# A change to a kernel

A Trainium2 kernel in raw Bass. Each change is traced through the code before it is run; then its result is given, and at the end why.

## The inputs

From the reference program:

~~~python
kernel_name = 'mk_adaln_ffn_d2_seqx_r8_6ee376'
~~~

The reference program's inputs, by name, type and shape:

~~~text
x: float32 [32, 128, 128]
fside_BxS_0: float32 [32, 128]
cond_1024: float32 [32, 128]
L0_cond_coeffs: float32 [3, 3, 3]
L0_ffn_Wg: float32 [128, 8]
L0_ffn_bg: float32 [8]
L0_ffn_W1: float32 [8, 128, 256]
L0_ffn_b1: float32 [8, 256]
L0_ffn_W2: float32 [8, 256, 128]
L0_ffn_b2: float32 [8, 128]
L1_cond_Wx: float32 [128, 128]
L1_cond_Wh: float32 [128, 128]
L1_cond_b: float32 [128]
L1_ffn_ln_scale: float32 [128]
L1_ffn_ln_bias: float32 [128]
L1_ffn_gate_w: float32 [8, 128]
L1_ffn_Wg: float32 [8, 128, 256]
L1_ffn_Wu: float32 [8, 128, 256]
L1_ffn_Wd: float32 [8, 256, 128]
L1_ffn_sWg: float32 [128, 256]
L1_ffn_sWu: float32 [128, 256]
L1_ffn_sWd: float32 [256, 128]
~~~

## The kernel

This version passes the check below. Parts that the changes do not touch are left out, as marked.

~~~python
from contextlib import ExitStack
import concourse.bass as bass
from concourse import mybir
ALU = mybir.AluOpType
ACT = mybir.ActivationFunctionType
F32 = mybir.dt.float32
F32R = mybir.dt.float32r
I32 = mybir.dt.int32
U32 = mybir.dt.uint32
AX_X = mybir.AxisListType.X
P = 128
B, T, D = 32, 128, 128
E, HID, TOPK = 8, 256, 2
NC = HID // P
STEPS = 16
BLK = STEPS * B
TOK = T * B
NB = TOK // BLK
NT = BLK // P
# ... lines 20 to 28 left out
LATE = tuple(range(SPLIT, NB))
# ... lines 30 to 33 left out
ALL_SLOTS, FULL_SLOTS = TOPK * TOK // P + E - 1, (16, 40)
assert all(full <= TOPK * blocks * BLK // P - (E - 1) for full, blocks in zip(FULL_SLOTS, (GROUPS[CUT][-1] + 1, SPLIT)))
SLOTS = tuple(n for full in FULL_SLOTS for n in (full, ALL_SLOTS - full))
SEGMENTS = E, 2 * E, E, 2 * E
DONE = tuple(TOPK * blocks * BLK // P + E - 1 for blocks in (GROUPS[CUT][-1] + 1, SPLIT))
FIRST_SLOT = tuple(part * FULL_SLOTS[layer] for layer in range(2) for part in range(2))
SHARED_SLOTS = len(LATE) * NT
READ = 4
# ... lines 42 to 45 left out
ROW = D + 2
# ... lines 47 to 50 left out
STATE_RING, SILU_RING, ACT_RING, WEIGHT_RING, WEIGHTS_AHEAD = 4, 3, 4, 4, 2
CONSTS = {}
for _name, _size in (("ident", P), ("tri", P), ("ones", P), ("center", P), ("ramp", E), ("region", E), ("ids", TOK // P * TOPK),
                     ("dest", max(LAYER_SLOTS)), ("full", TOK // P), ("whole", TOK // P), ("upto", 4 * E * E), ("slot", max(WIDE)), ("power", GT), ("pad", ROW)):
    CONSTS[_name] = slice(sum(s.stop - s.start for s in CONSTS.values()),
# ... lines 56 to 65 left out
def scatter_step(m):
    dense = m - (SPLIT - 2) * NT * TOPK
    return (LAG + 1) * STEPS + 3 + 2 * m if dense < 0 else STEPS * (NB - 1) + 1 + 3 * dense // 2
# ... lines 69 to 71 left out
LOADED_TOGETHER = range(2, NB, 2)
# ... lines 73 to 88 left out
SUM_FROM = 60
HALF_SUMS = -(-(ALL_SLOTS - SUM_FROM) // 4) * 4
FIRST_OUT = 2
def sums_until(n):
    return n + 1 + min(n + 1, HALF_SUMS // 4)
# ... lines 94 to 97 left out
LATE_LOGITS = b_use(NB - 1) + 1
# ... lines 99 to 104 left out
def group_of(n):
    return next((g, blocks.index(n)) for g, blocks in enumerate(GROUPS) if n in blocks)
# ... lines 107 to 109 left out
    return sum(NT if layer else tiles_of(0, m) for m in range(n) if m % (2 + layer) == q)
class Chain:
    def __init__(self, eng, sem):
        self.eng, self.sem, self.n = eng, sem, 0
    def __call__(self, ins):
        self.n += 1
        ins.then_inc(self.sem, 1)
        self.eng.wait_ge(self.sem, self.n)
def constant_tables():
# ... lines 119 to 123 left out
    c[:, CONSTS["center"]] = np.eye(P) - 1.0 / D
# ... lines 125 to 127 left out
    c[:, CONSTS["ids"]] = t // NT * BLK + p * NT + t % NT + k * TOK
# ... lines 129 to 136 left out
def build(nc, consts, x, fside_BxS_0, cond_1024, L0_cond_coeffs, L0_ffn_Wg, L0_ffn_bg, L0_ffn_W1, L0_ffn_b1,
          L0_ffn_W2, L0_ffn_b2, L1_cond_Wx, L1_cond_Wh, L1_cond_b, L1_ffn_ln_scale, L1_ffn_ln_bias,
          L1_ffn_gate_w, L1_ffn_Wg, L1_ffn_Wu, L1_ffn_Wd, L1_ffn_sWg, L1_ffn_sWu, L1_ffn_sWd, out):
    regions = [nc.dram_tensor(f"regions{k}", (PAD_ROWS + P, ROW), F32, kind="Internal").ap() for k in range(2)]
    results = [nc.dram_tensor(f"results{k}", (TOPK * TOK + LAYER_SLOTS[k] * P, D), F32, kind="Internal").ap() for k in range(2)]
    with ExitStack() as ctx:
        def sb(name, shape, dt=F32):
            return ctx.enter_context(nc.sbuf_tensor(name, shape, dt))
        def sem(name):
            return ctx.enter_context(nc.semaphore(name))
        def by_layer(name):
            return [sem(f"{name}{k}") for k in range(2)]
        def by_part(name):
            return [sem(f"{name}{k}") for k in range(4)]
        def carve(buf, *shapes):
            at = 0
            for shape in shapes:
                size = 1
                for s in shape:
                    size *= s
                part, at = buf[:, at:at + size], at + size
                if len(shape) == 2:
                    part = part.rearrange("p (a b) -> p a b", a=shape[0])
                elif len(shape) == 4:
                    part = part.rearrange("p (a b c d) -> p a b c d", a=shape[0], b=shape[1], c=shape[2])
                yield part
        banks = ctx.enter_context(nc.psum_tensor("banks", [P, 8, BLK], F32))
        poly_ps = [banks[:, k, :] for k in (0, 1, 2, 3, 5)]
        turn_x_ps, bank_c, bank_b = banks[:, 6, :], banks[:, 4, :], banks[:, 7, :]
        param_ps, logit_ps = bank_b[:, 2 * P:3 * P], bank_b[:, P:2 * P]
        gate1_ps = banks[:, 3, 0:2 * E]
        pair_ps, acc, rnn_ps = banks[:, 0:2, :], banks[:, 2:4, :], banks[:, 5:7, :]
        turned_ps = banks[:, 4:6, :]
        def up_of(layer, q):
            return banks[:, q % 2, :] if layer else banks[:, q % 2, 0:HID]
        def result_of(layer, q):
            return banks[:, 2 + q % 2 if layer else (3, 7)[q % 2], 0:D]
        def turned_of(layer, r):
            return banks[:, 4 + r % 2, 0:P] if layer else banks[:, 2, 0:P]
        act_turned_ps = banks[:, 6:8, :]
        most_ps = bank_b[:, 3 * P:3 * P + E]
        count_ps = banks[:, 0, 0:E], bank_c[:, 2 * P:2 * P + E], turned_ps[:, RANKS_ROW % 2, 2 * P:2 * P + E]
        def rank_ps(layer, n):
            return bank_b if layer == 0 else turned_ps[:, RANKS_ROW % 2, :] if n == LAST_ROUND else bank_c
        first_w = sb("first_w", [P, 3 * NT * TOPK * ROW + 7 * BLK])
        w1, w2, b2 = (first_w[:, k * E * HID:k * E * HID + (HID, HID, D)[k] * E] for k in range(3))
        wgu, wd = sb("wgu", [P, E * 2 * HID]), sb("wd", [P, E * HID])
        wgu_hi, wgu_lo = sb("wgu_hi", [P, E * 2 * HID], F32R), sb("wgu_lo", [P, E * 2 * HID], F32R)
        sw_raw = sb("sw_raw", [P, 3 * HID])
        last_logits = sb("last_logits", [P, GT * E])
        wx, wh = sb("wx", [P, P]), sb("wh", [P, P])
        wgate0, gate_b0 = sb("wgate0", [P, E]), sb("gate_b0", [P, E])
        gate_b1, wgate1, wgate1c = sb("gate_b1", [P, E]), sb("wgate1", [P, E]), sb("wgate1c", [P, E])
        prow, pcol, lnb_tile = sb("prow", [P, P]), sb("pcol", [P, P]), sb("lnb_tile", [P, P])
        const_sb = sb("const_sb", [P, CONST_COLS])
        const = {k: const_sb[:, s] for k, s in CONSTS.items()}
        ident = const["ident"]
        coef, xpow = sb("coef", [96, 9]), sb("xpow", [96, D])
        ypow, scond, delta = sb("ypow", [96, 2, T]), sb("scond", [96, 3, T]), sb("delta", [96, B])
        hT, base = sb("hT", [P, (NB + 1) * BLK]), sb("base", [P, NB, BLK])
        parts_buf = sb("parts", [P, NB * TOPK * BLK])
        parts = parts_buf.rearrange("p (n k t) -> p n k t", n=NB, k=TOPK)
        sfac_buf, xT, hrow0 = carve(parts_buf, (3, BLK), (2, BLK), (2, GT, TOPK, ROW))
        sfac = sfac_buf[0:96, :, :]
        stream = sb("stream", [P, 3 * BLK])
        x1T, zt, z = (stream[:, k * BLK:(k + 1) * BLK] for k in range(3))
        hrow1, silu_out, gated, work = carve(first_w, (3, NT, TOPK, ROW), (2, BLK), (2, BLK), (1, 3 * BLK))
        def temporaries(d):
            buf = work[:, 0, :] if d >= 2 else parts_buf if d else stream[:, :]
            return carve(buf, (SEGMENTS[d], TOK // P), (SEGMENTS[d], SEGMENTS[d]), (WIDE[d], SEGMENTS[d]), (3, WIDE[d]))
# ... lines 207 to 215 left out
        ids = const["ids"].rearrange("p (n t k) -> p n t k", n=NB, k=TOPK)
# ... lines 217 to 220 left out
        before = [sb(f"before{q}", [P, GT, E]) for q in range(2)]
# ... lines 222 to 226 left out
        silu_row, act_row, act_col = (sb(name, [P, size, HID]) for name, size in (
            ("silu_row", SILU_RING), ("act_row", ACT_RING), ("act_col", ACT_RING)))
        y_row = sb("y_row", [P, OUT_RING, D])
        y_dest = sb("y_dest", [P, OUT_RING], U32)
        state0, slot_w1 = sb("state0", [P, STATE_RING, P]), sb("slot_w1", [P, WEIGHT_RING, HID])
        (consts_in, params_in, cond_in, w1_in, w2_in, bias_in, wgu_in, wd_in, shared_in, small_in, rnn_w_in,
         parts0_in, y_out) = [
            sem(s) for s in ("consts_in", "params_in", "cond_in", "w1_in", "w2_in", "bias_in", "wgu_in", "wd_in", "shared_in",
                             "small_in", "rnn_w_in", "parts0_in", "y_out")]
        x_in = [sem(f"x_in{n}") for n in range(NB)]
        (cleared, sfac_ready, params_turned, pcol_copied, pcol_ready, gate1_ready, gate1_taken) = [
            sem(s) for s in ("cleared", "sfac_ready", "params_turned", "pcol_copied", "pcol_ready", "gate1_ready", "gate1_taken")]
        (x_turned, x_copied, poly_ready, poly_taken, z_ready, z_turned, z_copied, logits_ready) = [
            sem(s) for s in ("x_turned", "x_copied", "poly_ready", "poly_taken", "z_ready", "z_turned", "z_copied", "logits_ready")]
        rank_ready, rank_taken = by_layer("rank_ready"), by_layer("rank_taken")
        d_ready, th_ready, chosen_ready, gates_ready, pos_ready = [
            by_layer(s) for s in ("d_ready", "th_ready", "chosen_ready", "gates_ready", "pos_ready")]
        ends_ready, table_ready, pads_done = [by_part(s) for s in ("ends_ready", "table_ready", "pads_done")]
        sums_ready, most_counted, most_taken, counted = [sem(s) for s in ("sums_ready", "most_counted", "most_taken", "counted")]
        count_taken = sem("count_taken")
        scattered = [[[sem(f"scattered{k}{q}{pick}") for pick in range(TOPK)] for q in range(2 + k)] for k in range(2)]
        (x1_ready, x1_turned, x1_copied, rnn_ready, h_done, b_ready, b_free, var_ready, rstd_ready) = [
            sem(s) for s in ("x1_ready", "x1_turned", "x1_copied", "rnn_ready", "h_done", "b_ready", "b_free", "var_ready", "rstd_ready")]
        (pair_ready, silu_done, prod_done, down1_done, base_done, wgu_cast, wgu_split, high_ready, slot_silu) = [
            sem(s) for s in ("pair_ready", "silu_done", "prod_done", "down1_done", "base_done", "wgu_cast", "wgu_split", "high_ready", "slot_silu")]
        weight_ready, act_turned, act_copied = sem("weight_ready"), sem("act_turned"), sem("act_copied")
        turned, state_ready, up_ready, slot_act, result_ready, y_ready = [
            by_layer(s) for s in ("turned", "state_ready", "up_ready", "slot_act", "result_ready", "y_ready")]
        one_added, summed, half_added = sem("one_added"), sem("summed"), sem("half_added")
        rows_in = [sem(f"rows_in{s}") for s in range(ROWS_RING)]
        results_out = [sem(f"results_out{s}") for s in range(OUT_MARKS)]
        parts1_in = [sem(f"parts1_in{n}") for n in range(NB)]
        dve_chain, scatter_go = sem("dve_chain"), sem("scatter_go")
        def next_blocks(g):
            return GROUPS[g + 1] if g + 1 < NG else ()
        def hcols(n, off=0, size=BLK):
            return bass.ds((n + 1) * BLK + off, size)
        def counted_after(layer, n):
            return layer and {SPLIT - 1: 1, LAST_ROUND: 2}.get(n)
        def table_values(eng, d, at, count, most):
            return nc.values_load_multi_w_load_instructions(
                tables[d][0:1, bass.ds(at, count)], engines=[eng.engine], min_val=0, max_val=most,
                skip_runtime_bounds_check_because="the vector engine clamped the table's values")[1]
        def shared(w, part, c):
            return w[:, part * HID + c * P:part * HID + (c + 1) * P]
        x_quarters = x.rearrange("b (n q r) d -> q b n (r d)", n=NB, q=4)
        y_quarters = out.rearrange("b (n q r) d -> q b n (r d)", n=NB, q=4)
        result_rows = [r[0:TOPK * TOK, :].rearrange("(k n p r) d -> n p k (r d)", k=TOPK, n=NB, r=NT) for r in results]
        block = ctx.enter_context(nc.Block())
        @block.sync
        def _(sp):
            def load_x(first, blocks):
                for q in range(4):
                    sp.dma_start(base[q * B:(q + 1) * B, first:first + blocks, :], x_quarters[q][:, first:first + blocks, :]).then_inc(
                        x_in[first], 16)
            def finish_regions(d):
                sp.wait_ge(ends_ready[d], 1)
                for row in table_values(sp, d, PADS_AT_COL[d], E, PAD_ROWS - P):
                    sp.dma_start(regions[d // 2][bass.ds(row, P), :], const["pad"]).then_inc(pads_done[d], 16)
            def slot_rows(d, middle=lambda: None, beside=lambda r: None):
                layer, start = d // 2, FIRST_SLOT[d]
                sp.wait_ge(table_ready[d], 1)
                for j in range(SLOTS[d]):
                    if j % READ == 0:
                        first_rows = table_values(sp, d, ROWS_AT_COL[d] + j, READ, PAD_ROWS)
                    if j == 0:
                        sent_until = (CUT + 1, NG, SPLIT, NB)[d]
                        for q, sent in enumerate(scattered[layer]):
                            for pick in range(TOPK):
                                sp.wait_ge(sent[pick], 16 * tiles_on(layer, q, sent_until))
                        if d % 2:
                            sp.wait_ge(pads_done[d], 16 * (E + 1))
                    r = start + j
                    if r >= ROWS_RING:
                        sp.wait_ge(y_ready[layer], layer * SHARED_SLOTS + r - ROWS_RING + 1)
                    beside(r)
                    s = r % ROWS_RING
                    sp.dma_start(rows[layer][:, s, :], regions[layer][bass.ds(first_rows[j % READ], P), :]).then_inc(rows_in[s], 16)
                    if j == PADS_AT[layer]:
                        middle()
            def results_landed(layer, count):
                for s in range(OUT_MARKS):
                    sp.wait_ge(results_out[s], 16 * (earlier(layer, s, OUT_MARKS) + ring_uses(s, OUT_MARKS, count)))
            def load_parts(n):
                sp.dma_start(parts[:, n, :, :], result_rows[1][n]).then_inc(parts1_in[n], 16)
            def load_weights():
                sp.dma_start(w1.rearrange("p (e h) -> p e h", e=E), L0_ffn_W1.rearrange("e d h -> d e h")).then_inc(w1_in, 16)
                for c in range(NC):
                    sp.dma_start(w2.rearrange("p (e c d) -> p e c d", c=NC, d=D)[:, :, c, :],
                                  L0_ffn_W2[:, c * P:(c + 1) * P, :].rearrange("e h d -> h e d")).then_inc(w2_in, 16)
                sp.dma_start(b2, L0_ffn_b2.rearrange("e d -> (e d)").partition_broadcast(P)).then_inc(bias_in, 16)
                sp.dma_start(sw_raw[:, 0:HID], L1_ffn_sWg).then_inc(shared_in, 16)
                sp.dma_start(sw_raw[:, HID:2 * HID], L1_ffn_sWu).then_inc(shared_in, 16)
                sp.dma_start(sw_raw[:, 2 * HID:].rearrange("p (c d) -> p c d", c=NC), L1_ffn_sWd.rearrange("(c h) d -> h c d", c=NC)).then_inc(shared_in, 16)
                wgu_v = wgu.rearrange("p (e g h) -> p e g h", e=E, g=2)
                sp.dma_start(wgu_v[:, :, 0, :], L1_ffn_Wg.rearrange("e d h -> d e h")).then_inc(wgu_in, 16)
                sp.dma_start(wgu_v[:, :, 1, :], L1_ffn_Wu.rearrange("e d h -> d e h")).then_inc(wgu_in, 16)
                for c in range(NC):
                    sp.dma_start(wd.rearrange("p (e c d) -> p e c d", c=NC, d=D)[:, :, c, :],
                                  L1_ffn_Wd[:, c * P:(c + 1) * P, :].rearrange("e h d -> h e d")).then_inc(wd_in, 16)
                sp.dma_start(wx[:, :], L1_cond_Wx).then_inc(rnn_w_in, 16)
                sp.dma_start(wh[:, :], L1_cond_Wh).then_inc(rnn_w_in, 16)
            sp.dma_start(const_sb[:, :], consts).then_inc(consts_in, 16)
            sp.dma_start(xpow[B:, :], fside_BxS_0.unsqueeze(0).to_broadcast([2, B, D])).then_inc(cond_in, 16)
            load_x(0, 1)
            sp.wait_ge(cleared, 1)
            sp.dma_start(prow[ROW_H0:ROW_H0 + B, :], cond_1024).then_inc(params_in, 16)
            sp.dma_start(prow[ROW_GATE:ROW_GATE + E, :], L1_ffn_gate_w).then_inc(params_in, 16)
            for row, v in ((ROW_LNS, L1_ffn_ln_scale), (ROW_LNB, L1_ffn_ln_bias), (ROW_CB, L1_cond_b)):
                sp.dma_start(prow[row:row + 1, :], v.rearrange("(o d) -> o d", o=1)).then_inc(params_in, 16)
            sp.dma_start(prow[ROW_B1:ROW_B1 + NC * E, :], L0_ffn_b1.rearrange("e (c h) -> (e c) h", c=NC)).then_inc(params_in, 16)
            sp.dma_start(wgate0[:, :], L0_ffn_Wg).then_inc(small_in, 16)
            sp.dma_start(gate_b0[:, :], L0_ffn_bg.rearrange("(o e) -> o e", o=1).partition_broadcast(P).squeeze(1)).then_inc(small_in, 16)
            load_x(1, 1)
            for first in LOADED_TOGETHER:
                load_x(first, 2)
# ... lines 343 to 347 left out
            def load_parts0(n):
# ... lines 349 to 352 left out
                sp.dma_start(parts[:, n, :, :], result_rows[0][n]).then_inc(parts0_in, 16)
# ... lines 354 to 358 left out
            for n in range(len(LOAD_AT), NB):
# ... lines 360 to 366 left out
            for n in range(FIRST_OUT):
                sp.wait_ge(summed, sums_until(n))
                for q in range(4):
                    sp.dma_start(y_quarters[q][:, n, :], base[q * B:(q + 1) * B, n, :]).then_inc(y_out, 16)
            results_landed(1, LAYER_SLOTS[1])
            for n in range(SPLIT, NB):
                load_parts(n)
            for n in range(FIRST_OUT, NB):
                sp.wait_ge(summed, sums_until(n))
                for q in (2, 3):
                    sp.dma_start(y_quarters[q][:, n, :], base[q * B:(q + 1) * B, n, :]).then_inc(y_out, 16)
            sp.wait_ge(y_out, NB * 4 * 16)
        @block.gpsimd
        def _(pool):
# ... lines 381 to 417 left out
            def split_wgu(e):
                pool.wait_ge(wgu_cast, e + 1)
                cols_e = slice(e * 2 * HID, (e + 1) * 2 * HID)
# ... lines 421 to 439 left out
            for i in range(LAG, NB):
# ... lines 441 to 450 left out
            for r in range(LAYER_SLOTS[1]):
                for i, at in enumerate(SCATTER_AT):
# ... lines 453 to 456 left out
        def _(act):
# ... lines 458 to 466 left out
            def copy_z(n):
# ... lines 468 to 473 left out
                nc.scalar.copy(dst[:, :, :, D + 1:D + 2].squeeze(3), ids[:, n, :, :])
                for k in range(TOPK):
                    ins = nc.scalar.copy(hrow0[:, g % 2, part * NT:(part + 1) * NT, k, 0:D], src)
                ins.then_inc(z_copied, 1)
            def router_tanh(layer, n):
                act.wait_ge(d_ready[layer], n + 1)
                part = slice(0, tiles_of(layer, n))
                nc.scalar.activation(rt["th"][:, part, :], rt["d"][:, part, :], ACT.Tanh,
                                     scale=0.5 / (TEMP if layer == 0 else 1.0)).then_inc(th_ready[layer], 1)
            def cast_wgu(e):
                cols_e = slice(e * 2 * HID, (e + 1) * 2 * HID)
                nc.scalar.copy(wgu_hi[:, cols_e], wgu[:, cols_e]).then_inc(wgu_cast, 1)
            def copy_turned0(j):
# ... lines 487 to 489 left out
                nc.scalar.copy(state0[:, j % STATE_RING, :], turned_of(0, j)).then_inc(state_ready[0], 1)
            def gelu(j, e):
# ... lines 492 to 494 left out
                for c in range(NC):
                    chunk = slice(c * P, (c + 1) * P)
                    ins = nc.scalar.activation(act_col[:, j % ACT_RING, chunk], up_of(0, j)[:, chunk], ACT.Gelu,
                                               bias=pcol[:, bass.ds(e * NC + ROW_B1 + c, 1)])
                ins.then_inc(slot_act[0], 1)
            def copy_act(q):
# ... lines 501 to 503 left out
                nc.scalar.copy(act_col[:, q % ACT_RING, :], act_turned_ps[:, q % 2, 0:HID]).then_inc(act_copied, 1)
# ... lines 505 to 537 left out
            def copy_rows(n, k):
# ... lines 539 to 545 left out
                ins = nc.scalar.copy(hrow1[:, n % 3, :, k, 0:D], bank_b.rearrange("p (t d) -> p t d", t=NT))
                if k == TOPK - 1:
                    ins.then_inc(b_free, 1)
# ... lines 549 to 554 left out
            def stream_body(i, p):
                n, ahead = i - LAG, i + 1 < NB
# ... lines 557 to 578 left out
            def slot_silu_of(q):
# ... lines 580 to 582 left out
                nc.scalar.activation(silu_row[:, q % SILU_RING, :], up_of(1, q)[:, 0:HID], ACT.Silu).then_inc(slot_silu, 1)
# ... lines 584 to 625 left out
            for i in range(LAG, NB):
                stream_body(i, i % 2)
            slots1()
            for n in range(FIRST_OUT, NB):
                act.wait_ge(summed, sums_until(n))
                for q in (0, 1):
                    act.dma_start(y_quarters[q][:, n, :], base[q * B:(q + 1) * B, n, :]).then_inc(y_out, 16)
        @block.vector
        def _(dve):
# ... lines 635 to 652 left out
            def condition(n):
# ... lines 654 to 660 left out
                dve.tensor_tensor(zt, p1, zt, ALU.add).then_inc(poly_taken, 1)
# ... lines 662 to 666 left out
                dve.tensor_tensor(z, p0, zt, ALU.add).then_inc(z_ready, 1)
# ... lines 668 to 673 left out
            def logits0(g):
                dve.wait_ge(logits_ready, GROUPS[g][-1] + 1)
                tiles = tiles_of(0, g)
                link(dve.tensor_tensor(rt["logit"][:, 0:tiles, :], logit_ps[:, 0:tiles * E].rearrange("p (t e) -> p t e", e=E),
                                       per_expert(gate_b0, tiles), ALU.add))
            def variance1(n):
# ... lines 680 to 682 left out
                for k, (m, t) in enumerate(tiles):
                    ins = dve.bn_stats(stats[:, k, :], hrow1[:, m % 3, t, 0, 0:D])
                link(ins)
                for k in range(len(tiles)):
                    ins = dve.bn_aggr(moments[:, k, :], stats[:, k, :])
                link(ins)
                dve.tensor_scalar(var[:, 0:len(tiles)], moments[:, 0:len(tiles), 1:2].squeeze(2), LN_EPS, None, ALU.add).then_inc(var_ready, 1)
            def logits1(n):
# ... lines 691 to 701 left out
                link(dve.tensor_tensor(logit, logit, per_expert(gate_b1, tiles), ALU.add))
            def choose_one(layer, n):
# ... lines 704 to 711 left out
                link(dve.scalar_tensor_tensor(out=d2, in0=one1, scalar=NEG, in1=d, op0=ALU.mult, op1=ALU.add))
                dve.tensor_reduce(m2, d2, AX_X, ALU.max).then_inc(d_ready[layer], 1)
                dve.wait_ge(d_ready[layer], n + 1)
            def choose_two(layer, n):
# ... lines 716 to 722 left out
                if layer == 0:
                    dve.tensor_tensor(mask[:, 0:tiles, :], one1, two, ALU.add).then_inc(chosen_ready[0], 1)
                else:
                    link(dve.tensor_tensor(mask[:, 0:tiles, :], one1, two, ALU.add))
                    now, after = before[n % 2], before[1 - n % 2]
                    for t in range(tiles - 1):
                        link(dve.tensor_tensor(now[:, t + 1, :], now[:, t, :], mask[:, t, :], ALU.add))
                    dve.tensor_tensor(after[:, 0, :], now[:, tiles - 1, :], mask[:, tiles - 1, :], ALU.add).then_inc(chosen_ready[1], 1)
# ... lines 731 to 734 left out
            def gate_values(layer, n):
# ... lines 736 to 739 left out
                link(dve.tensor_scalar(den, th, -1.0, 1.0, ALU.mult, ALU.add))
                dve.reciprocal(den, den)
                link(dve.tensor_scalar(num, th, 1.0, None, ALU.add))
                link(dve.tensor_tensor(e, num, den, ALU.mult))
                dve.tensor_scalar(rs["top"][:, 0:tiles], e2, 1.0, None, ALU.add)
                link(dve.tensor_reduce(rs["sum"][:, 0:tiles], rt["e"][:, 0:tiles, 0:E], AX_X, ALU.add))
                link(dve.scalar_tensor_tensor(out=rs["den"][:, 0:tiles], in0=rs["sum"][:, 0:tiles], scalar=(EPS0, EPS1)[layer],
                                              in1=rs["top"][:, 0:tiles], op0=ALU.mult, op1=ALU.add))
                link(dve.reciprocal(rs["inv"][:, 0:tiles], rs["den"][:, 0:tiles]))
            def gate_rows(layer, n, q):
# ... lines 750 to 764 left out
                dve.tensor_copy(hrow[:, 0:tiles, 0, D:D + 1].squeeze(2), rs["inv"][:, 0:tiles])
                if layer:
                    dve.tensor_copy(hrow[:, 0:tiles, :, D + 1:D + 2].squeeze(3), ids[:, first:first + count, :, :].rearrange("p n t k -> p (n t) k"))
                dve.tensor_tensor(hrow[:, 0:tiles, 1, D:D + 1].squeeze(2), e2, rs["inv"][:, 0:tiles], ALU.mult).then_inc(gates_ready[layer], 1)
# ... lines 769 to 772 left out
            def positions(layer, n, q):
# ... lines 774 to 778 left out
                dve.tensor_tensor(rank, rank_ps(layer, n)[:, 0:tiles * E].rearrange("p (t e) -> p t e", e=E),
                                  per_expert(const["region"], tiles), ALU.add).then_inc(rank_taken[layer], 1)
# ... lines 781 to 784 left out
                if layer == 0:
                    link(dve.tensor_reduce(new_choices[:, :], rt["mask"][:, 0:tiles, :].rearrange("p t e -> p e t"), AX_X, ALU.add))
                dve.wait_ge(rank_taken[layer], n + 1)
                for k, chosen in enumerate(("one1", "two")):
                    ins = dve.tensor_tensor(picks[k][:, 0:tiles, :], rank, rt[chosen][:, 0:tiles, :], ALU.mult)
                link(ins)
                if layer == 0 and n < NG - 1:
                    ins = dve.tensor_tensor(choices[:, :], choices[:, :], new_choices[:, :], ALU.add)
                    if n == CUT:
                        ins.then_inc(sums_ready, 1)
                for k in range(TOPK):
                    ins = dve.tensor_reduce(pos_f[:, 0:tiles, k:k + 1].squeeze(2), picks[k][:, 0:tiles, :], AX_X, ALU.add)
                link(ins)
                places = pos1[:, q * NT:q * NT + tiles, :] if layer else pos0[q][:, 0:tiles, :]
                dve.tensor_copy(places, pos_f[:, 0:tiles, :]).then_inc(pos_ready[layer], 1)
            def find_ends(d):
# ... lines 801 to 803 left out
                link(dve.tensor_tensor(ends[:, 0:E], all_counts, const["region"], ALU.add))
                dve.tensor_copy(tables[d][:, PADS_AT_COL[d]:], ends[:, 0:E]).then_inc(ends_ready[d], 1)
                dve.wait_ge(ends_ready[d], 1)
            def sum_up_to(d, tiles):
# ... lines 808 to 811 left out
                link(dve.tensor_reduce(ends[:, 0:n], upto_v[:, :, :], AX_X, ALU.add))
            def count_tiles(d, some_counts, threshold):
# ... lines 814 to 817 left out
                link(dve.tensor_reduce(blocks[:, 0:n], filled[:, :, :], AX_X, ALU.add))
            def find_blocks(d):
                n = SEGMENTS[d]
                if d % 2 == 0:
                    count_tiles(d, early_counts, "whole")
                    sum_up_to(d, blocks[:, 0:E])
                    link(dve.tensor_scalar(over[:, :], ends[:, 0:E], -float(FULL_SLOTS[d // 2]), 0.0, ALU.add, ALU.max))
# ... lines 825 to 835 left out
            def sum_table(d):
# ... lines 837 to 842 left out
                link(dve.tensor_reduce(slot_e, passed[:, :, :], AX_X, ALU.add))
                link(dve.tensor_tensor(passed[:, :, :], passed[:, :, :], blocks[:, 0:SEGMENTS[d]].unsqueeze(1).to_broadcast(by_slot), ALU.mult))
                link(dve.tensor_reduce(starts, passed[:, :, :], AX_X, ALU.add))
            def write_table(d):
# ... lines 847 to 850 left out
                if d % 2:
                    link(dve.tensor_scalar(starts, starts, used[:, 0:1], None, ALU.add))
# ... lines 853 to 856 left out
                link(dve.scalar_tensor_tensor(out=slot_row, in0=starts, scalar=float(P), in1=slot_row, op0=ALU.mult, op1=ALU.add))
# ... lines 858 to 864 left out
            def copy_w1(j, e):
                if j >= WEIGHT_RING:
                    dve.wait_ge(up_ready[0], j - WEIGHT_RING + 1)
                dve.tensor_copy(slot_w1[:, j % WEIGHT_RING, :], w1[:, bass.ds(e * HID, HID)]).then_inc(weight_ready, 1)
            def gate_result(layer, r, e=None):
# ... lines 870 to 875 left out
                gate, result = row[:, D:D + 1], result_of(layer, q)
                if layer == 0:
                    link(dve.tensor_tensor(y, result, b2[:, bass.ds(e * D, D)], ALU.add))
                    result = y
                dve.tensor_tensor(y_dest[:, s:s + 1], row[:, D + 1:D + 2], const["dest"][:, r:r + 1], ALU.min)
                dve.tensor_scalar(y, result, gate, None, ALU.mult).then_inc(y_ready[layer], 1)
            def slots0():
                lag, count, experts = DOWN_LAG[0], LAYER_SLOTS[0], {}
                for j in range(-WEIGHTS_AHEAD, count + lag):
                    w = j + WEIGHTS_AHEAD
                    if w < count:
                        if w % READ == 0:
                            d = int(w >= SLOTS[0])
                            experts.update(enumerate(table_values(dve, d, w - FIRST_SLOT[d], READ, E - 1), w))
# ... lines 890 to 898 left out
            def add_one(n):
                dve.wait_ge(x_in[load_of(n)], 4 * 16)
                dve.wait_ge(parts0_in, 16 * (n + 1))
                dve.tensor_tensor(parts[:, n, 0, :], base[:, n, :], parts[:, n, 0, :], ALU.add).then_inc(one_added, 1)
            def sum_x1(n):
                dve.wait_ge(one_added, n + 1)
                dve.tensor_tensor(base[:, n, :], parts[:, n, 0, :], parts[:, n, 1, :], ALU.add).then_inc(x1_ready, 1)
# ... lines 906 to 912 left out
            def add_shared(n):
                dve.wait_ge(down1_done, NC * (n + 1))
                dve.wait_ge(x1_ready, n + 1)
                block_rows = base[:, bass.ds(n, 1), :].squeeze(1)
                dve.tensor_tensor(block_rows, acc[:, n % 2, :], block_rows, ALU.add).then_inc(base_done, 1)
            def stream_body(i):
# ... lines 919 to 924 left out
                if i + 1 < NB:
# ... lines 926 to 936 left out
            def split_turned(r):
# ... lines 938 to 940 left out
                dve.tensor_tensor(state_lo[:, r % STATE_RING, :], turned_of(1, r), state_hi[:, r % STATE_RING, :].bitcast(F32),
                                  ALU.subtract).then_inc(state_ready[1], 1)
            def multiply_slot(q):
# ... lines 944 to 946 left out
                dve.tensor_tensor(act_row[:, q % ACT_RING, :], silu_row[:, q % SILU_RING, :], up_of(1, q)[:, HID:2 * HID],
                                  ALU.mult).then_inc(slot_act[1], 1)
            def add_shared_slot(q):
                dve.wait_ge(result_ready[1], q + 1)
                n, t = LATE[q // NT], q % NT
                tile = base[:, n, t * P:(t + 1) * P]
                dve.tensor_tensor(tile, result_of(1, q), tile, ALU.add).then_inc(y_ready[1], 1)
# ... lines 954 to 967 left out
                    if q == 1:
                        add_shared(SPLIT - 1)
                    if q == 2:
                        variance1(last)
                    for r in rows_at(q):
                        split_turned(r)
                    if q >= lag:
                        finish(q - lag)
                    if q == POST_AT["logits"]:
                        logits1(last)
                    if q == POST_AT["one"]:
                        choose_one(1, last)
                    if q == POST_AT["two"]:
                        choose_two(1, last)
                    if q == POST_AT["gates"]:
                        gate_values(1, last)
                    if q == POST_AT["rows"]:
                        gate_rows(1, last, LATE[0] % 3)
                    if q == POST_AT["blocks"]:
                        find_blocks(3)
                    if q == POST_AT["slots"]:
                        make_table(3)
                for q in range(SHARED_SLOTS + LAYER_SLOTS[1] - lag, SHARED_SLOTS + LAYER_SLOTS[1]):
                    finish(q)
            def add_half(piece):
                n, k, half = piece // 4, piece // 2 % TOPK, slice(piece % 2 * BLK // 2, (piece % 2 + 1) * BLK // 2)
                if piece % 4 == 0:
                    dve.wait_ge(parts1_in[n], 16)
                if k:
                    dve.wait_ge(half_added, 2 * n + piece % 2 + 1)
                dve.tensor_tensor(base[:, n, half], base[:, n, half], parts[:, n, k, half], ALU.add).then_inc((half_added, summed)[k], 1)
            def add_parts(n):
                dve.wait_ge(parts1_in[n], 16)
                link(dve.tensor_tensor(base[:, n, :], base[:, n, :], parts[:, n, 0, :], ALU.add))
                dve.tensor_tensor(base[:, n, :], base[:, n, :], parts[:, n, 1, :], ALU.add).then_inc(summed, 1)
            dve.memset(xpow[0:32, :], 1.0)
            dve.memset(choices[:, :], 0.0)
            dve.memset(before[0][:, 0, :], 0.0)
            dve.memset(used[:, :], 0.0)
            dve.wait_ge(consts_in, 16)
            for g in range(3):
                dve.tensor_copy(delta[32 * g:32 * g + 32, :], const_sb[32 * g:32 * g + 32, 32 * g:32 * g + 32])
            dve.wait_ge(cond_in, 3 * 16)
            dve.tensor_tensor(ypow[:, 1, :], ypow[:, 0, :], ypow[:, 0, :], ALU.mult)
            link(dve.tensor_tensor(xpow[64:96, :], xpow[64:96, :], xpow[64:96, :], ALU.mult))
            for c in (2, 1, 0):
                link(dve.tensor_scalar(scond[:, c, :], ypow[:, 0, :], coef[:, 3 + c:4 + c], coef[:, c:c + 1], ALU.mult, ALU.add))
                link(dve.scalar_tensor_tensor(out=scond[:, c, :], in0=ypow[:, 1, :], scalar=coef[:, 6 + c:7 + c],
                                              in1=scond[:, c, :], op0=ALU.mult, op1=ALU.add))
                factor(0, c)
            condition(0)
            dve.wait_ge(small_in, 2 * 16)
            for g in range(NG):
                nexts = next_blocks(g)
                for n in nexts[:1]:
                    if n >= POOL_FACTORS:
                        factors(n)
                logits0(g)
                choose(0, g)
                for n in nexts:
                    if n < EARLY:
                        condition(n)
                gates(0, g, g % 2)
                positions(0, g, g % 2)
                if g == 1:
                    params_taken()
                if g == CUT:
                    dve.wait_ge(most_counted, 1)
                    dve.tensor_copy(early_counts, most_ps).then_inc(most_taken, 1)
                for n in nexts[1:]:
                    if n >= POOL_FACTORS:
                        factors(n)
                for n in nexts:
                    if n >= EARLY:
                        condition(n)
            dve.wait_ge(most_taken, 1)
            find_blocks(0)
            make_table(0)
            find_ends(1)
            dve.wait_ge(gate1_ready, 1)
            dve.tensor_copy(gate_b1[:, :], gate1_ps[:, 0:E])
            dve.tensor_copy(wgate1c[:, :], gate1_ps[:, E:2 * E]).then_inc(gate1_taken, 1)
            find_blocks(1)
            sum_table(1)
            dve.wait_ge(bias_in, 16)
            slots0()
            for i in range(LAG, NB):
                stream_body(i)
            slots1()
            for piece in range(LAYER_SLOTS[1] - SUM_FROM, HALF_SUMS):
                add_half(piece)
            for n in range(HALF_SUMS // 4, NB):
                add_parts(n)
        @block.tensor
        def _(pe):
            def mm(dst, w, v, start=True, stop=True, **kw):
                return nc.tensor.matmul(dst, w, v, start=start, stop=stop, **kw)
            def turn(bank, tiles, ready):
                for t, tile in enumerate(tiles):
                    ins = nc.tensor.transpose(bank[:, t * P:(t + 1) * P], tile, ident)
                ins.then_inc(ready, 1)
            def turn_x(n):
                pe.wait_ge(x_in[load_of(n)], 4 * 16)
                if n:
                    pe.wait_ge(x_copied, n)
                turn(turn_x_ps, [base[:, n, t * P:(t + 1) * P] for t in range(NT)], x_turned)
            def polynomial(n):
                for c in (2, 1, 0):
                    pe.wait_ge(sfac_ready, 3 * n + 3 - c)
                    k = 3 * n + 2 - c
                    if k >= len(poly_ps):
                        last, power = divmod(k - len(poly_ps), 3)
                        pe.wait_ge(*((z_ready, last + 1) if power == 2 else (poly_taken, 2 * last + power + 1)))
                    mm(poly_ps[k % len(poly_ps)], xpow[:, :], sfac[:, c, :]).then_inc(poly_ready, 1)
            def rows_and_logits(n):
                pe.wait_ge(z_ready, n + 1)
                if n:
                    pe.wait_ge(z_copied, n)
                turn(bank_c, [z[:, t * P:(t + 1) * P] for t in range(NT)], z_turned)
                g, part = group_of(n)
                if g and part == 0:
                    pe.wait_ge(d_ready[0], g)
                    pe.wait_ge(rank_taken[0], g)
                for t in range(NT):
                    at = (part * NT + t) * E
                    ins = mm(logit_ps[:, at:at + E], z[:, t * P:(t + 1) * P], wgate0[:, :])
                ins.then_inc(logits_ready, 1)
            def ranks0(g):
# ... lines 1096 to 1100 left out
                    pe.wait_ge(rank_taken[0], g)
                mm(dst, const["tri"], mask, stop=False, skip_group_check=True)
                mm(dst.rearrange("p (t e) -> p t e", e=E), const["ones"], choices[:, :].unsqueeze(1).to_broadcast([P, tiles, E]),
                   start=False, stop=False, skip_group_check=True)
                for t in range(1, tiles):
                    ins = mm(dst[:, t * E:], const["ones"], mask[:, 0:(tiles - t) * E], start=False, stop=(t == tiles - 1), skip_group_check=True)
                ins.then_inc(rank_ready[0], 1)
            def ranks1(n):
                tiles, d = tiles_of(1, n), counted_after(1, n)
                dst = rank_ps(1, n)[:, 0:tiles * E]
                pe.wait_ge(chosen_ready[1], n + 1)
                if n < LAST_ROUND:
                    pe.wait_ge(rank_taken[1], n)
                    pe.wait_ge(x1_copied, min(n + LAG + 2, NB))
                else:
                    pe.wait_ge(count_taken, 1)
                mm(dst, const["tri"], rt["mask"][:, 0:tiles, :].rearrange("p t e -> p (t e)"), stop=False, skip_group_check=True)
                if d:
                    mm(count_ps[d], const["ones"], before[1 - n % 2][:, 0, :], start=False, skip_group_check=True)
                mm(dst, const["ones"], before[n % 2][:, 0:tiles, :].rearrange("p t e -> p (t e)"),
                   start=False, skip_group_check=True).then_inc(rank_ready[1], 1)
            def count_most():
                pe.wait_ge(sums_ready, 1)
                mm(most_ps, const["ones"], choices[:, :]).then_inc(most_counted, 1)
            def count0():
                for t in range(tiles_of(0, NG - 1)):
                    mm(count_ps[0], const["ones"], rt["mask"][:, t, :], start=(t == 0), stop=False, skip_group_check=True)
                mm(count_ps[0], const["ones"], choices[:, :], start=False, skip_group_check=True).then_inc(counted, 1)
            def turn_rows(layer, r):
                s = r % ROWS_RING
                pe.wait_ge(rows_in[s], 16 * (earlier(layer, s, ROWS_RING) + r // ROWS_RING + 1))
                if r >= 1 + layer:
                    pe.wait_ge(state_ready[layer], r - layer)
                elif layer:
                    pe.wait_ge(rank_taken[1], LAST_ROUND)
                if layer and r == RANKS_ROW:
                    pe.wait_ge(rank_taken[1], LAST_ROUND + 1)
                    pe.wait_ge(count_taken, 2)
                nc.tensor.transpose(turned_of(layer, r), rows[layer][:, s, 0:D], ident).then_inc(turned[layer], 1)
            def hidden_slot(j):
                if j >= 2:
                    pe.wait_ge(slot_act[0], j - 1)
                pe.wait_ge(weight_ready, j + 1)
                pe.wait_ge(state_ready[0], j + 1)
                for c in range(NC):
                    chunk = slice(c * P, (c + 1) * P)
                    ins = mm(up_of(0, j)[:, chunk], slot_w1[:, j % WEIGHT_RING, chunk], state0[:, j % STATE_RING, :])
                ins.then_inc(up_ready[0], 1)
            def gate_and_up(q, e):
                pe.wait_ge(slot_act[1], q - 1)
                r = q - SHARED_SLOTS
                s = r % STATE_RING
                pe.wait_ge(state_ready[1], r + 1)
                expert = bass.ds(e * 2 * HID, 2 * HID)
                mm(up_of(1, q), state_hi[:, s, :], wgu_hi[:, expert], stop=False)
                mm(up_of(1, q), state_hi[:, s, :], wgu_lo[:, expert], start=False, stop=False)
                mm(up_of(1, q), state_lo[:, s, :], wgu_hi[:, expert], start=False).then_inc(up_ready[1], 1)
            def shared_gate_and_up(q):
                if q >= 2:
                    pe.wait_ge(slot_act[1], q - 1)
                else:
                    pe.wait_ge(prod_done, NC * SPLIT)
                mm(up_of(1, q), hT[:, hcols(LATE[q // NT], q % NT * P, P)], sw_raw[:, 0:2 * HID]).then_inc(up_ready[1], 1)
            def turn_act(q):
# ... lines 1165 to 1170 left out
            def slot_down(layer, j, w, at):
# ... lines 1172 to 1176 left out
                for c in range(NC):
                    ins = mm(result_of(layer, j), act_col[:, j % ACT_RING, c * P:(c + 1) * P],
                             w[:, bass.ds(at + c * P, P)], start=(c == 0), stop=(c == NC - 1))
                ins.then_inc(result_ready[layer], 1)
            def slots0():
# ... lines 1182 to 1185 left out
                for j in range(count + lag):
# ... lines 1187 to 1195 left out
                    if j < count:
                        if j % READ == 0:
# ... lines 1198 to 1200 left out
                            for k, e in enumerate(table_values(pe, d, j - FIRST_SLOT[d], READ, E - 1)[:count - j]):
# ... lines 1202 to 1205 left out
                    if j >= lag:
                        slot_down(0, j - lag, w2, experts.pop(j - lag) * HID)
# ... lines 1208 to 1216 left out
            def slots1():
# ... lines 1218 to 1220 left out
                for q in range(count + lag):
                    r = q - SHARED_SLOTS
                    if q == POST_AT["ranks"]:
                        pe.wait_ge(state_ready[1], RANKS_ROW - 1)
# ... lines 1225 to 1230 left out
                    elif q < count:
# ... lines 1232 to 1234 left out
                        if j % READ == 0:
                            for k, e in enumerate(table_values(pe, d, j, READ, E - 1)[:SLOTS[d] - j]):
# ... lines 1237 to 1242 left out
                    if lag <= q < SHARED_SLOTS + lag:
                        slot_down(1, q - lag, sw_raw, 2 * HID)
# ... lines 1245 to 1247 left out
                    if q >= SHARED_SLOTS + lag:
                        slot_down(1, q - lag, wd, experts.pop(q - lag - SHARED_SLOTS) * HID)
            def turn_back(n):
# ... lines 1251 to 1255 left out
                turn(bank_c, [base[:, n, t * P:(t + 1) * P] for t in range(NT)], x1_turned)
            def rnn_input(n, p, k):
# ... lines 1258 to 1261 left out
                cols = slice(k * BLK // 2, (k + 1) * BLK // 2)
# ... lines 1263 to 1273 left out
            def late_logits():
                pe.wait_ge(b_free, LATE_LOGITS)
                for k, (n, t) in enumerate((n, t) for n in LATE for t in range(NT)):
                    ins = mm(bank_b[:, k * E:(k + 1) * E], hT[:, hcols(n, t * P, P)], wgate1c[:, :])
                ins.then_inc(b_ready, 1)
            def logits1(n, tiles):
                if tiles[0] == 0:
                    pe.wait_ge(b_free, b_use(n) + 1)
                for t in tiles:
                    ins = mm(bank_b[:, t * E:(t + 1) * E], hT[:, hcols(n, t * P, P)], wgate1c[:, :])
                if tiles[-1] == NT - 1:
                    ins.then_inc(b_ready, 1)
            def pair(n, c, part, k):
# ... lines 1287 to 1289 left out
                off = k * BLK // 2
                ins = mm(pair_ps[:, part, off:off + BLK // 2], shared(sw_raw, part, c), hT[:, hcols(n, off, BLK // 2)])
                if k:
                    ins.then_inc(pair_ready, 1)
            def down1(n, c, tiles):
# ... lines 1295 to 1298 left out
                for t in tiles:
                    tile = slice(t * P, (t + 1) * P)
                    ins = mm(acc[:, n % 2, tile], gated[:, c, tile], shared(sw_raw, 2, c), start=(c == 0 and t == 0),
                             stop=(c == NC - 1), skip_group_check=True)
                if tiles[-1] == NT - 1:
                    ins.then_inc(down1_done, 1)
            def stream_body(i, p):
                n, ahead = i - LAG, i + 1 < NB
                for s in range(STEPS):
                    rnn_step(i, p, s)
                    if not ahead:
                        for _ in range(FILL.get(s, 0)):
                            mm(rnn_ps[:, 1 - p, :], wgu_hi[:, 0:P], wgu_hi[:, 0:2 * HID])
# ... lines 1312 to 1383 left out
            for _ in range(GAP_FILL):
                mm(banks[:, 1, :], wgu_hi[:, 0:P], wgu_hi[:, 0:2 * HID])
# ... lines 1386 to 1391 left out
            for i in range(LAG, NB):
# ... lines 1393 to 1399 left out
def kernel(**inputs):
# ... lines 1401 to 1408 left out
    out = nc.dram_tensor("out", (B, T, D), F32, kind="ExternalOutput").ap()
# ... lines 1410 to 1412 left out
~~~

## The check

Each version is built for the chip and then run in the instruction-level simulator with its race detector on. The run must end, and the outputs must be finite and agree with the reference within bounds. A version can fail by a data race, a semaphore race, a deadlock, NaN or inf, wrong values, a read of memory that it has not written, or a refusal by the build. The simulator fills memory that was never written with NaN and refuses most reads of bytes that still belong to an earlier tile. The race detector takes semaphore waits and drains, with what follows from them, as order. Queue order serves between TensorE's matmuls and transposes, except in the row-tile case below; on another engine it does not order a compute instruction's write after an earlier compute instruction's read, whatever the distance. It also counts as data races, when nothing orders them, two engines on one PSUM bank and 32-partition quadrant, reads included; two matmuls from different row tiles of one tiling mode into one bank and quadrant; and two Pool instructions in which different Q7 cores both read or both write the same 16 partitions, the cores being counted from each operand's start partition. A wait on an engine's compute instruction covers its earlier compute instructions. Most reads of SBUF or PSUM bytes last written under another tensor's name are refused, padding included.

## Change 1, to the kernel above

~~~diff
--- before.py
+++ after.py
@@ -168,11 +168,11 @@
         pair_ps, acc, rnn_ps = banks[:, 0:2, :], banks[:, 2:4, :], banks[:, 5:7, :]
         turned_ps = banks[:, 4:6, :]
         def up_of(layer, q):
-            return banks[:, q % 2, :] if layer else banks[:, q % 2, 0:HID]
+            return banks[:, q % 2, :] if layer else banks[:, q % 2, q // 2 % 2 * HID:(q // 2 % 2 + 1) * HID]
         def result_of(layer, q):
-            return banks[:, 2 + q % 2 if layer else (3, 7)[q % 2], 0:D]
+            return banks[:, 2 + q % 2, 0:D] if layer else banks[:, (3, 7)[q % 2], q // 2 % 2 * D:(q // 2 % 2 + 1) * D]
         def turned_of(layer, r):
-            return banks[:, 4 + r % 2, 0:P] if layer else banks[:, 2, 0:P]
+            return banks[:, 4 + r % 2, 0:P] if layer else banks[:, 2, r % 2 * P:(r % 2 + 1) * P]
         act_turned_ps = banks[:, 6:8, :]
         most_ps = bank_b[:, 3 * P:3 * P + E]
         count_ps = banks[:, 0, 0:E], bank_c[:, 2 * P:2 * P + E], turned_ps[:, RANKS_ROW % 2, 2 * P:2 * P + E]
@@ -1129,8 +1129,8 @@
             def turn_rows(layer, r):
                 s = r % ROWS_RING
                 pe.wait_ge(rows_in[s], 16 * (earlier(layer, s, ROWS_RING) + r // ROWS_RING + 1))
-                if r >= 1 + layer:
-                    pe.wait_ge(state_ready[layer], r - layer)
+                if r >= 2:
+                    pe.wait_ge(state_ready[layer], r - 1)
                 elif layer:
                     pe.wait_ge(rank_taken[1], LAST_ROUND)
                 if layer and r == RANKS_ROW:
~~~

### Trace

1. The diff, hunk by hunk.
   - `up_of(0, q)`: still bank `q % 2`, now columns 0:256 or 256:512 by `q // 2 % 2`.
   - `result_of(0, q)`: still bank 3 or 7, now columns 0:128 or 128:256 by `q // 2 % 2`. The layer 1 form gives the same bytes as before.
   - `turned_of(0, r)`: still bank 2, now columns 0:128 or 128:256 by `r % 2`.
   - `turn_rows`: the wait on `state_ready[layer]` goes from "r >= 1 + layer, value r - layer" to "r >= 2, value r - 1".

2. `up_of`, layer 0. Slots 0, 1, 2, 3, 4 use bank 0 low, bank 1 low, bank 0 high, bank 1 high, bank 0 low. The end is 2*256 = 512 fp32, exactly one bank. `hidden_slot(j)` keeps `pe.wait_ge(slot_act[0], j - 1)`. For j = 2 that is 1, so gelu 0 has finished reading bank 0. For j = 5 it is 4, so gelu 3 is done with bank 1. Gelu j-1 may still run, but in the other bank. Each chunk is a single start=True matmul, so clearing bits over the bank harms no open sum. The reader `gelu` slices `up_of(0, j)[:, chunk]` by the same function, and the shapes agree.

3. Could the high half of bank 0 meet `count_ps[0]`, columns 0:8? Bank sharing existed already at columns 0:256, and a `first_mm` clears the whole bank in either form. The high half adds no overlap with columns 0:8.

4. `result_of`, layer 0. Slots 0 to 4 use bank 3 low, 7 low, 3 high, 7 high, 3 low. The accumulation runs over c = 0, 1 in consecutive matmuls, so only one group is open in the bank. The waits of `slot_down` (1172 to 1176) are left out, but the diff does not alter them and the bank sequence is unchanged. Bank 7 columns 128:256 were `logit_ps`. Its readers, `logits0`, come before `find_blocks(0)` and `slots0()` on DVE, and a result needs weights that DVE copies in `slots0` through `weight_ready`. `gate_result` reads through `result_of`, so the reader moves too.

5. `turn_rows`, layer 1. Old: r >= 2 waits for r - 1, and r = 0, 1 take the `elif`. New: identical. Banks 4 and 5 alternate, so the copy left outstanding is in the other bank.

6. `turn_rows`, layer 0. Old values: r = 1 waits for 1, r = 2 for 2, r = 10 for 10. The copy of row r-1 was always finished before bank 2 was written again. New values: r = 0 and r = 1 have no wait, r = 2 waits for 1, r = 10 for 9. `layer` is 0, so the `elif` adds nothing. The last row, LAYER_SLOTS[0] - 1, follows the same rule.

7. Are the bytes safe? Row 1 writes columns 128:256 while ACT's `nc.scalar.copy(state0[:, j % STATE_RING, :], turned_of(0, j))` for j = 0 reads 0:128. Row 2 returns to 0:128 after copy 0. No byte is overwritten early.

8. Is the bank safe? Both halves lie in bank 2 across all four quadrants. The Trainium skill's PSUM page says TensorE writing and ScalarE reading one bank and quadrant at once collide, even at disjoint columns, and it asks for semaphores by bank. So transpose r must be ordered after copy r-1, and the printed wait now covers only copy r-2.

9. Does another PE wait close it? `hidden_slot(j)` has `pe.wait_ge(state_ready[0], j + 1)`. If transpose r always came after `hidden_slot(r - 1)`, copy r-1 would be covered. If row r is turned before that slot, to stay ahead of the matmuls, nothing printed covers it. The body of PE `slots0` at 1182 to 1185, 1187 to 1195 and 1202 to 1205 is left out, so the position is not visible. The old wait had value r, and the relaxed one has an effect only where rows are turned ahead.

10. Other orders: `rows_in[s]` comes from a load gated by `y_ready` only for r >= ROWS_RING, which says nothing about copy 0 against row 1. `slot_down` trails by its lag. Its own waits are unseen, but it concerns older slots. The copy's wait on `turned[0]` orders it after its own transpose, not before the next one.

11. Hang or wrong data? Wait values only decrease, and each remains reachable. `state0` ring reuse is guarded in the left-out lines of `copy_turned0`, which are unaltered. Bytes match everywhere, so values would be right.

12. Weighing: the up and result halves keep their bank-wide waits, and layer 1 is unchanged. The remaining place is bank 2 in layer 0, where the wait was the bank guard and is now one row short. The expected failure is a PSUM bank conflict between PE transpose 1 and ACT copy 0, unless the unseen loop order turns each row only after the previous slot's `hidden_slot`.

Verdict before the run: it fails with a data race (chance of passing: 14 in 100).

### Result

The version failed with a data race.

~~~text
PsumBankConflict: PSUM bank conflict (core 0): Activation READ(banks) and the earlier PE WRITE(banks) both use PSUM bank 2, partitions 0-31, and nothing orders them: the earlier instruction is PE instruction #213 and engine Activation is only synchronized with PE instructions through #212.
Prior Instruction I-9594 :  PE Matmult wait:S[rows_in1]>=16 out=[dt.float32@banks_set+1152:[[4096, 128], [1, 128]]] in=[dt.float32@const_sb_set:[[1177, 128], [1, 128]], dt.float32@wgu_lo_set+130:[[4096, 128], [1, 128]]] start_tensor_calc=True stop_tensor_calc=True is_transpose=True tile_size=(128, 128) tile_position=(0, 0)  update:S[turned0]++1
Current Instruction I-2794 : ACT TensorCopy wait:S[turned0]>=1 out=[dt.float32@state0_set:[[512, 128], [1, 128]]] in=[dt.float32@banks_set+1024:[[4096, 128], [1, 128]]]  update:S[state_ready0]++1
~~~

## Why change 1 failed

Another version passed the same check. Against the failing version (the hunks that bear on the fault; 4 others are left out):

~~~diff
--- before.py
+++ after.py
@@ -168,11 +168,11 @@
         pair_ps, acc, rnn_ps = banks[:, 0:2, :], banks[:, 2:4, :], banks[:, 5:7, :]
         turned_ps = banks[:, 4:6, :]
         def up_of(layer, q):
-            return banks[:, q % 2, :] if layer else banks[:, q % 2, q // 2 % 2 * HID:(q // 2 % 2 + 1) * HID]
+            return banks[:, q % 2, :] if layer else banks[:, q % 2, 0:HID]
         def result_of(layer, q):
-            return banks[:, 2 + q % 2, 0:D] if layer else banks[:, (3, 7)[q % 2], q // 2 % 2 * D:(q // 2 % 2 + 1) * D]
+            return banks[:, 2 + q % 2 if layer else (3, 7)[q % 2], 0:D]
         def turned_of(layer, r):
-            return banks[:, 4 + r % 2, 0:P] if layer else banks[:, 2, r % 2 * P:(r % 2 + 1) * P]
+            return banks[:, 4 + r % 2, 0:P] if layer else banks[:, 2, 0:P]
         act_turned_ps = banks[:, 6:8, :]
         most_ps = bank_b[:, 3 * P:3 * P + E]
         count_ps = banks[:, 0, 0:E], bank_c[:, 2 * P:2 * P + E], turned_ps[:, RANKS_ROW % 2, 2 * P:2 * P + E]
@@ -1129,8 +1143,8 @@
             def turn_rows(layer, r):
                 s = r % ROWS_RING
                 pe.wait_ge(rows_in[s], 16 * (earlier(layer, s, ROWS_RING) + r // ROWS_RING + 1))
-                if r >= 2:
-                    pe.wait_ge(state_ready[layer], r - 1)
+                if r >= 1 + layer:
+                    pe.wait_ge(state_ready[layer], r - layer)
                 elif layer:
                     pe.wait_ge(rank_taken[1], LAST_ROUND)
                 if layer and r == RANKS_ROW:
~~~

The cause is the weakened wait in `turn_rows`, `if r >= 2: pe.wait_ge(state_ready[layer], r - 1)`. In layer 0, row 1 now waits only for `rows_in1`, and row 2 for one finished copy.

Transpose 0 is PE #212. It writes `banks` +1024, which is bank 2 at column 0 since 2*512 = 1024, and raises `turned0` to 1. Activation's copy waits for `turned0` >= 1, so it is ordered after #212 only. Transpose 1 is #213. It writes +1152, the same bank at column 128, while that copy may still read +1024. The columns are disjoint, but the bank and quadrant are shared.

The old kernel was protected by `if r >= 1 + layer` with `r - layer`: row 1 waited for `state_ready[0]` >= 1, row r for copy r-1.

The repair restores that wait, which is the real cure. Taking `turned_of` back to `0:P` also restores the bytes that the old wait protects. With the weak wait alone restored to one column range, the bytes themselves would overlap (not run).

The rule stands in the message and in the Trainium skill's PSUM page: two engines on one bank and quadrant at once collide, even at disjoint columns, and the chip does not arbitrate. A chip is exposed to `PSUM_COLLISION` and wrong copied state whenever the two overlap in time.

The trace in hindsight. The forecast was right. Step 8 decided it: the halves share bank 2, and the wait covers only copy r-2. Step 12 named the very pair reported, transpose 1 against copy 0. Step 9 rested on left-out lines: where PE `slots0` turns row 1 relative to `hidden_slot(0)`. The message settles that doubt, since #213 directly follows #212 in what Activation is synchronized with and the transpose waits only on `rows_in1`. Step 4 relied on unseen `slot_down` waits and step 11 on unseen lines of `copy_turned0`. The run stopped earlier, so it settles neither; the new `up_of` and `result_of` halves were not run to the end.

To carry over. When a PSUM buffer is split into column halves of one bank and the producer's wait is relaxed by one, check the wait per bank and quadrant, because disjoint columns do not permit a TensorE write beside another engine's read. The same relaxed wait is sound where the halves are separate banks, as in layer 1 here.
